# Transformer layer with routed gated experts, two attention blocks and looped feed-forward

A Trainium2 kernel in raw Bass, and a series of changes to it. Each change is traced through the code, then its result is given.

`make_plan` lists the steps of a layer over 1024 tokens in two halves of 512: routed gated units, two attention blocks and two loops over eight experts. Every compute engine walks `PLAN` in order and runs its own part of each step. TensorE steps are numbered, and step n fills PSUM bank n % 8 and then adds one to `pe_filled`. The engine that evacuates the bank adds one to that bank's `bank_read`; `fill` makes step n wait until step n - 8 has been read, and `was_read` makes consumers wait for the evacuated data. DMA semaphores and the named semaphores in `s` order the remaining hand-offs through SBUF.

## The inputs

The reference program's inputs, by name, type and shape:

~~~text
x: float32 [32, 32, 128]
cond_64: float32 [32, 64]
mask_BxS_bf1: bool [32, 32]
L0_cond_wt: float32 [8, 128]
L0_cond_wg: float32 [8, 64]
L0_cond_w_gate: float32 [8, 128, 64]
L0_cond_w_up: float32 [8, 128, 64]
L0_cond_w_down: float32 [8, 64, 128]
L0_cond_sw_gate: float32 [128, 128]
L0_cond_sw_up: float32 [128, 128]
L0_cond_sw_down: float32 [128, 128]
L0_attn_w_qkv: float32 [128, 384]
L0_attn_w_proj: float32 [128, 128]
L0_attn_b_proj: float32 [128]
L0_cond2_g_norm: float32 [128]
L0_cond2_Wq: float32 [128, 1024]
L0_cond2_Wkv: float32 [128, 128]
L0_cond2_q_scale: float32 [64]
L0_cond2_k_scale: float32 [64]
L0_cond2_null_attn_bias: float32 [16]
L0_cond2_w0: float32 [1, 128]
L0_cond2_b0: float32 [128]
L0_cond2_g0: float32 [128]
L0_cond2_w1: float32 [128, 128]
L0_cond2_b1: float32 [128]
L0_cond2_g1: float32 [128]
L0_cond2_w2: float32 [128, 16]
L0_cond2_b2: float32 [16]
L0_cond2_Wout: float32 [1024, 128]
L0_cond2_g_out: float32 [128]
L0_ffn_norm_w: float32 [128]
L0_ffn_router_w: float32 [128, 8]
L0_ffn_w1: float32 [8, 128, 256]
L0_ffn_w3: float32 [8, 128, 256]
L0_ffn_w2: float32 [8, 256, 128]
~~~

## The kernel

This version passes the check below. Parts that the changes do not touch are left out, as marked.

~~~python
from contextlib import ExitStack
import numpy as np
import concourse.bass as bass
from concourse import mybir
F32 = mybir.dt.float32
F32R = mybir.dt.float32r
U8 = mybir.dt.uint8
ALU = mybir.AluOpType
ACT = mybir.ActivationFunctionType
AX_X = mybir.AxisListType.X
P = 128
SEQ = 32
NSEQ = 32
D = 128
TOK = SEQ * NSEQ
HALF = 512
NH = TOK // HALF
TILES = TOK // P
TPH = HALF // P
SPT = P // SEQ
SPH = HALF // SEQ
E = 8
M = 64
PAIRS = E // 2
UNITS = PAIRS + 1
G = 64
F = 256
FC = F // P
LOOPS = 2
AH, AD = 16, 8
AG = 4
CH, CD = 16, 64
HP = CH // 2
KEYS = SEQ + 1
KC = 2 * KEYS
HC = 4 * KC
BANKS = 8
SM_COLS = HP * KC
NEG = -1.0e30
COLS = ["g_norm", "norm_w", "q_scale", "k_scale", "null_k"]
ROWS = [("b_proj", D), ("g_out", D), ("null_bias", CH), ("w0", D), ("b0", D), ("g0", D),
        ("b1", D), ("g1", D), ("b2", CH)]
def offsets(parts):
    at, out = 0, {}
    for name, width in parts:
        out[name] = (at, at + width)
        at += width
    return out, at
CONST_AT, CONST_W = offsets([
    ("ident", P), ("mask_g", AG), ("mask_j", AG), ("mask_v", 4), ("mask_vc", 2), ("ones_pair", 2 * 32),
    ("ones_h2", P), ("toeplitz", 64), ("select", PAIRS * P), ("causal", KEYS), ("rank", E), ("position", 1),
    ("power", 16)])
PACK_A_AT, PACK_A_W = offsets([
    ("wt", E), ("s_gate", P), ("s_up", P), ("gate", PAIRS * P), ("up", PAIRS * P), ("down", PAIRS * D),
    ("s_down", D)])
PACK_B_AT, PACK_B_W = offsets([
    ("wqkv", 3 * D), ("wproj", D), ("cols", len(COLS)), ("wk", CD), ("wv", CD), ("router", E),
    ("rel_w1", D), ("rel_w2", CH)])
PACK_C_AT, PACK_C_W = offsets([("cond", NSEQ), ("wg", E)])
ROW_AT, ROW_W = offsets(ROWS)
def constants():
    c = np.zeros((P, CONST_W), np.float32)
    p = np.arange(P)
    def put(name, a):
        lo, hi = CONST_AT[name]
        c[:a.shape[0], lo:hi] = a.reshape(a.shape[0], hi - lo)
# ... lines 67 to 79 left out
    put("select", np.concatenate([r[:, None] == 2 * u + p // M for u in range(PAIRS)], 1))
    q = p % SEQ
    put("causal", np.concatenate([(np.arange(SEQ) > q[:, None]) * NEG, np.zeros((P, 1))], 1))
    put("rank", np.tile(np.arange(E, 0, -1.0), (P, 1)))
    put("position", q[:, None])
    put("power", np.full((P, 16), -0.5))
    return c
def make_plan():
    def a_units(h):
        for u in (PAIRS, *range(PAIRS)):
            yield from (("ga", h, u), ("ua", h, u))
    def attention_b(h, after):
        first = [[("bs", h, t), ("bv", h, t)] + [("bn", h, t - 1)] * (t > 0) for t in range(TPH)]
        if after is None:
            return [s for part in first for s in part] + [("bn", h, TPH - 1)]
        second = b_second(after)
        out = []
        for t in range(TPH):
            out += second[t] + first[t]
        return out + [("bn", h, TPH - 1)] + [s for part in second[TPH:] for s in part]
    def b_second(h):
        out = []
        for t in range(TPH + 2):
            part = []
            if t < TPH:
                part.append(("bt", h, t))
            if 0 <= t - 1 < TPH:
                part.append(("bp", h, t - 1))
            if 0 <= t - 2 < TPH:
                part.append(("bo", h, t - 2))
            out.append(part)
        return out + [[("ln", h)]]
    def c_first(h):
        yield from (("ln2", h), ("xn", h), ("ck", h))
        for hp in range(HP):
            yield ("cq", h, hp)
        yield from (("ck2", h), ("kT", h), ("ss", h))
        for t in range(TPH):
            yield ("cv", h, t)
        yield ("s2", h)
    def c_second(h):
        for t in range(TPH + 5):
            if t < TPH:
                yield from (("bm", h, t), ("cs", h, t, 0), ("cs", h, t, 1), ("ca", h, t))
            if 0 <= t - 1 < TPH:
                yield ("cm", h, t - 1)
            if 0 <= t - 2 < TPH:
                yield ("cn", h, t - 2)
            if 0 <= t - 3 < TPH:
                yield from (("ct", h, t - 3, 0), ("ct", h, t - 3, 1))
            if 0 <= t - 4 < TPH:
                yield from (("cp", h, t - 4, 0), ("cp", h, t - 4, 1))
            if 0 <= t - 5 < TPH:
                yield ("co", h, t - 5)
    def experts(l, h):
        yield from (("fn", l, h), ("fm", l, h), ("fT", l, h), ("fr", l, h))
        for e in range(E + 1):
            if e < E:
                for f in range(FC):
                    yield from (("g", l, h, e, f), ("u", l, h, e, f))
                    if e == 0 and f == 0:
                        yield ("fw", l, h)
            if e:
                yield ("y", l, h, e - 1)
    plan = [("xT", 0), ("lg", 0), ("xT", 1), ("lg", 1), ("w", 0), *a_units(0), ("w", 1), ("wT", 0)]
    plan += [("wB", 0, u) for u in range(PAIRS)]
    plan += [("rel1",), ("relT1",), ("null",)]
    plan += [*list(a_units(1))[:4], ("yT", 0), *list(a_units(1))[4:], ("wT", 1), ("relM1",), ("relT2",)]
    plan += [("wB", 1, u) for u in range(PAIRS)] + [("relM2",)]
    plan += [("bq", 0), ("bk", 0), *attention_b(0, None), ("yT", 1)]
    plan += [("bias", 0), ("bias", 1), ("split_q", 0), ("split_q", 1)]
    plan += [("bq", 1), ("bk", 1), *attention_b(1, 0)]
    plan += [("split", e) for e in range(E)]
    plan += [s for part in b_second(1) for s in part]
    plan += [*c_first(0)]
    plan += [*c_second(0), *c_first(1), *c_second(1)]
    for l in range(LOOPS):
        for h in range(NH):
            plan += [*experts(l, h)]
            if l == LOOPS - 1:
                plan += [("out", h)]
    return plan
PE_STEPS = {"xT", "lg", "ga", "ua", "wT", "wB", "yT", "relT1", "relM1", "relT2", "relM2", "bias", "null",
            "bq", "bk", "bv", "bs", "bt", "bp", "bo", "xn", "ck", "kT", "cv", "cq", "ss", "s2", "cs", "ct",
            "cp", "co", "fT", "fr", "g", "u", "y"}
PLAN = make_plan()
NUMBER = {s: n for n, s in enumerate(s for s in PLAN if s[0] in PE_STEPS)}
def layer_kernel(nc, x, pack_a, pack_b, pack_c, rows, null_v, key_mask, w_q, w_out, w13, w2, consts, out):
    with ExitStack() as ctx:
        def sb(name, shape, dt=F32):
            return ctx.enter_context(nc.sbuf_tensor(name, shape, dt))
        def sem(name):
            return ctx.enter_context(nc.semaphore(name))
        bank = [ctx.enter_context(nc.psum_tensor(f"bank{i}", [P, 512], F32)) for i in range(BANKS)]
# ... lines 174 to 177 left out
        r_sb = sb("r_sb", [P, ROW_W])
        def const(name, parts=P):
            return c_sb[0:parts, CONST_AT[name][0]:CONST_AT[name][1]]
        def pack_a_at(name):
            return a_sb[:, PACK_A_AT[name][0]:PACK_A_AT[name][1]]
        def pack_b_at(name):
            return b_sb[:, PACK_B_AT[name][0]:PACK_B_AT[name][1]]
        def row(name, parts=P):
            return r_sb[0:parts, ROW_AT[name][0]:ROW_AT[name][1]]
        def column(name):
            n = PACK_B_AT["cols"][0] + COLS.index(name)
            return b_sb[:, n:n + 1]
# ... lines 190 to 207 left out
        SIL, HR = 4, 6
# ... lines 209 to 217 left out
        SMR = 5
# ... lines 219 to 231 left out
        def small(*shape):
            n = int(np.prod(shape))
            a = tiny[:, used[0]:used[0] + n]
            used[0] += n
            if len(shape) == 2:
                return a.rearrange("p (a b) -> p a b", a=shape[0])
            return a
# ... lines 239 to 258 left out
        zvar = small(2 * TPH)
        zr = small(2 * TPH)
        fss = [small(TPH) for _ in range(2)]
        fr = [small(TPH) for _ in range(2)]
        kscale8 = small(1)
        nk = small(4)
        rel = sb("rel", [SEQ, D])
        relT = sb("relT", [P, SEQ])
        rel_s = small(16)
        rel_h = small(CH)
        mask_u8 = sb("mask_u8", [P, TILES * SEQ], U8)
        mneg = sb("mneg", [P, TILES, SEQ])
        d_const, d_a, d_c, d_b, d_row, d_mask, d_null = (
            sem(f"d_{n}") for n in ("const", "a", "c", "b", "row", "mask", "null"))
        d_x = [sem(f"d_x{i}") for i in range(NH)]
        d_wq = [sem(f"d_wq{i}") for i in range(2)]
        d_13 = [sem(f"d_13_{i}") for i in range(4)]
        d_w2, d_wout, d_out = sem("d_w2"), sem("d_wout"), sem("d_out")
        pe_filled = sem("pe_filled")
        bank_read = [sem(f"bank_read{i}") for i in range(BANKS)]
        dve_chain, act_chain, pool_chain = sem("dve_chain"), sem("act_chain"), sem("pool_chain")
        s = {n: sem("s_" + n) for n in (
            "consts_r", "cond", "rt_exp", "wpk", "leaky", "xb", "b_exp", "b_rsum", "p_norm", "var", "rstd", "xn", "n_hi",
            "n_lo", "kss", "rk", "kd", "sq", "ssmm", "rq_sqrt", "rq", "bm", "bias", "c_add", "c_sub", "c_exp",
            "c_rsum", "c_norm", "zvar", "zr", "z", "fss", "fr", "zn", "wq_hi", "wq_lo", "w13_hi", "w13_lo",
            "rel_silu_in", "rel_silu", "relvar", "relr", "null_sq", "null_p", "null_kT", "outrow",
            "kscale", "mneg", "zero")}
        def tokens_of(v, pairs=HP):
            return v.rearrange("p (c n) -> p c n", c=pairs)[:, :, 0:2 * SEQ].rearrange("p c (a k) -> p c a k", a=2)
        def nulls_of(v, pairs=HP):
            return v.rearrange("p (c n) -> p c n", c=pairs)[:, :, 2 * SEQ:KC]
        def over_keys(v, pairs=HP):
            return v.rearrange("p (c a) -> p c a", a=2).unsqueeze(3).broadcast_to([P, pairs, 2, SEQ])
        def bank_of(step):
            return bank[NUMBER[step] % BANKS]
        def filled(eng, step):
            eng.wait_ge(pe_filled, NUMBER[step] + 1)
        def read_out(ins, step):
            ins.then_inc(bank_read[NUMBER[step] % BANKS], 1)
        def was_read(eng, step):
            n = NUMBER[step]
            eng.wait_ge(bank_read[n % BANKS], n // BANKS + 1)
        def order(kind):
            return {st[1:]: n + 1 for n, st in enumerate(st for st in PLAN if st[0] == kind)}
# ... lines 303 to 306 left out
        soft_n = {(st[0], *st[1:]): n for n, st in enumerate(soft)}
        def sm_slot(kind, h, t):
            return soft_n[(kind, h, t)] % SMR
        def sm_user_before(kind, h, t):
            n = soft_n[(kind, h, t)] - SMR
            if n < 0:
                return None
            k, hh, tt = soft[n]
            return ("bt", hh, tt) if k == "bs" else ("ct", hh, tt, 1)
        block = ctx.enter_context(nc.Block())
        @block.sync
        def _(sp):
            sp.dma_start(c_sb[:], consts).then_inc(d_const, 16)
            xv = x.rearrange("(t p) d -> p t d", p=P)
            sp.dma_start(xb[:, 0:TPH], xv[:, 0:TPH]).then_inc(d_x[0], 16)
            sp.dma_start(g_sb[:], pack_c).then_inc(d_c, 16)
            sp.dma_start(a_sb[:], pack_a).then_inc(d_a, 16)
            sp.dma_start(xb[:, TPH:], xv[:, TPH:]).then_inc(d_x[1], 16)
            sp.dma_start(r_sb[:], rows.broadcast_to([P, ROW_W])).then_inc(d_row, 16)
            sp.dma_start(b_sb[:], pack_b).then_inc(d_b, 16)
            for b in range(SPT):
                src = key_mask.rearrange("(t b) k -> b t k", b=SPT)[b:b + 1].broadcast_to([SEQ, TILES, SEQ])
                sp.dma_start(mask_u8[b * SEQ:(b + 1) * SEQ, :].rearrange("p (t k) -> p t k", k=SEQ),
                             src).then_inc(d_mask, 16)
            for n in range(2):
                sp.dma_start(sq[:, n, :], w_q[:, n * 512:(n + 1) * 512]).then_inc(d_wq[n], 16)
            for slot in range(2, 4):
                sp.dma_start(sq[:, slot, :], w13[:, slot - 2, :]).then_inc(d_13[slot], 16)
            sp.dma_start(wout_sb[:].rearrange("p c n -> p (c n)"), w_out).then_inc(d_wout, 16)
            sp.dma_start(w2_sb[:].rearrange("p e f n -> p (e f n)"), w2).then_inc(d_w2, 16)
            for e in range(2, E):
                slot = (e + 2) % 4
                if e < 4:
                    sp.wait_ge(s["wq_lo"], e - 1)
                else:
                    sp.wait_ge(s["w13_lo"], e - 3)
                sp.dma_start(sq[:, slot, :], w13[:, e, :]).then_inc(d_13[slot], 16)
            filled(sp, ("bp", NH - 1, TPH - 1))
            for slot in range(4):
                sp.dma_start(vC[64:66, slot, :, :],
                             null_v.unsqueeze(1).broadcast_to([2, SPT, P])).then_inc(d_null, 16)
            ov = out.rearrange("(t p) d -> p t d", p=P)
            for h in range(NH):
                sp.wait_ge(s["outrow"], h + 1)
                sp.dma_start(ov[:, h * TPH:(h + 1) * TPH], z[:, h * TPH:(h + 1) * TPH]).then_inc(d_out, 16)
            sp.wait_ge(d_out, 16 * NH)
        def split_load(eng, e):
            slot = (e + 2) % 4
            if slot < 2:
                eng.wait_ge(d_13[slot], 16 * (e // 4 + 1))
            else:
                eng.wait_ge(d_13[slot], 16 * (e // 4 + 1))
            return sq[:, slot, :]
        @block.tensor
        def _(pe):
            def fill(step):
                n = NUMBER[step]
                if n >= BANKS:
                    pe.wait_ge(bank_read[n % BANKS], n // BANKS)
                return bank[n % BANKS]
            def done(mm):
                mm.then_inc(pe_filled, 1)
            def three_pass(o, wh, wl, h):
                pe.matmul(o, wh, nTh[:, h, :], start=True, stop=False)
                pe.matmul(o, wl, nTh[:, h, :], start=False, stop=False)
                return pe.matmul(o, wh, nTl[:, h, :], start=False, stop=True)
            pe.wait_ge(d_const, 16)
            for st in PLAN:
                kind, a = st[0], st[1:]
# ... lines 376 to 382 left out
                elif kind == "lg":
                    h, = a
                    pe.wait_ge(d_a, 16)
                    pe.wait_ge(d_c, 16)
                    was_read(pe, ("xT", h))
                    pe.wait_ge(s["cond"], h + 1)
# ... lines 389 to 404 left out
                elif kind == "wB":
                    h, u = a
                    pe.wait_ge(s["consts_r"], 1)
                    was_read(pe, ("wT", h))
                    mm = pe.matmul(o[:], sel_r[:, u * P:(u + 1) * P], wTr[:, h, :], start=True, stop=True)
# ... lines 410 to 416 left out
                elif kind in ("relT1", "relT2"):
                    pe.wait_ge(s["rel_silu"], 1 if kind == "relT1" else 2)
                    mm = pe.transpose(o[:, 0:SEQ], rel[:, :], ident[0:SEQ, 0:SEQ])
                elif kind == "relM1":
                    pe.wait_ge(d_b, 16)
                    was_read(pe, ("relT1",))
                    mm = pe.matmul(o[0:SEQ, 0:D], relT[:, :], pack_b_at("rel_w1"), start=True, stop=True)
                elif kind == "relM2":
                    was_read(pe, ("relT2",))
                    mm = pe.matmul(o[0:SEQ, 0:CH], relT[:, :], pack_b_at("rel_w2"), start=True, stop=True)
                elif kind == "bias":
                    was_read(pe, ("relM2",))
                    for k in range(a[0] * 16, a[0] * 16 + 16):
                        shift = const("toeplitz", SEQ)[:, 31 - k:63 - k]
                        for b in range(SPT):
                            mm = pe.matmul(o[b * SEQ:(b + 1) * SEQ, (k % 16) * CH:(k % 16 + 1) * CH], shift,
                                           rel_h[0:SEQ, :], start=True, stop=True)
                elif kind == "null":
                    pe.wait_ge(s["null_sq"], 1)
                    mm = pe.matmul(o[:, 0:1], const("ones_h2"), nk[:, 0:1], start=True, stop=True)
                elif kind in ("bq", "bk"):
                    h, = a
                    was_read(pe, ("yT", h))
                    pe.wait_ge(d_b, 16)
                    w = wqkv[:, 0:D] if kind == "bq" else wqkv[:, D:2 * D]
                    mm = pe.matmul(o[:], w, xyT[:, h, :], start=True, stop=True)
# ... lines 443 to 480 left out
                elif kind == "xn":
                    h, = a
                    pe.wait_ge(s["xn"], h + 1)
                    for t in range(TPH):
                        mm = pe.transpose(o[:, t * P:(t + 1) * P], z[:, h * TPH + t, :], ident)
# ... lines 486 to 504 left out
                elif kind == "cq":
                    h, hp = a
                    pe.wait_ge(s["n_lo"], n_order[("xn", h)])
                    pe.wait_ge(s["wq_lo"], hp // 4 + 1)
                    mm = three_pass(o[:], wqh[:, hp * P:(hp + 1) * P], wql[:, hp * P:(hp + 1) * P], h)
# ... lines 510 to 542 left out
                elif kind == "cp":
# ... lines 544 to 546 left out
                    was_read(pe, ("cv", h, t))
                    pe.wait_ge(d_null, 16 * 4)
                    p = pT[0:KC, t % 2, :].rearrange("p (c n) -> p c n", c=HP)
                    for i in range(2):
# ... lines 551 to 572 left out
                elif kind in ("g", "u"):
                    l, h, e, f = a
                    pe.wait_ge(s["n_lo"], n_order[("fT", l, h)])
                    pe.wait_ge(s["w13_lo"], e + 1)
                    c0 = f * P + (F if kind == "u" else 0)
# ... lines 578 to 590 left out
        def _(act):
            def copy(o, i, **k):
                return act.activation(o, i, ACT.Copy, **k)
            act.wait_ge(d_const, 16)
            for st in PLAN:
                kind, a = st[0], st[1:]
# ... lines 597 to 599 left out
                elif kind == "lg":
                    h, = a
                    was_read(act, st)
                    act.activation(rt_p[h], rt_p[h], ACT.Exp, scale=0.5).then_inc(s["rt_exp"], 1)
                elif kind == "ga":
                    filled(act, st)
# ... lines 606 to 615 left out
                elif kind in ("rel1", "relM1"):
                    act.wait_ge(s["rel_silu_in"], 1 if kind == "rel1" else 2)
                    act.activation(rel[:, :], rel[:, :], ACT.Silu).then_inc(s["rel_silu"], 1)
                elif kind in ("relT1", "relT2"):
                    filled(act, st)
                    read_out(copy(relT[:, :], bank_of(st)[:, 0:SEQ]), st)
                elif kind == "bq":
                    h, = a
                    filled(act, st)
                    if h:
                        filled(act, ("bs", h - 1, TPH - 1))
                    for g in range(AG):
                        ins = copy(qg[:, g, :], bank_of(st)[:], scale=const("mask_g")[:, g:g + 1])
                    read_out(ins, st)
                elif kind == "bs":
                    h, t = a
                    was_read(act, st)
                    v = sm[:, sm_slot("bs", h, t), 0:HALF]
                    act.activation(v, v, ACT.Exp).then_inc(s["b_exp"], 1)
                elif kind == "bt":
                    h, t = a
                    filled(act, st)
                    n = h * TPH + t
                    if n >= 2:
                        filled(act, ("bp", (n - 2) // TPH, (n - 2) % TPH))
                    read_out(copy(pT[:, t % 2, 0:HALF], bank_of(st)[:]), st)
# ... lines 642 to 704 left out
        def _(pool):
            n_chain = [0]
            def link(ins):
                n_chain[0] += 1
                ins.then_inc(pool_chain, 1)
                pool.wait_ge(pool_chain, n_chain[0])
            power = const("power")
            pool.memset(kTb[:, :, :], 0.0).then_inc(s["zero"], 1)
            pool.wait_ge(d_const, 16)
            for st in PLAN:
                kind, a = st[0], st[1:]
                if kind == "lg":
                    h, = a
                    pool.wait_ge(d_c, 16)
                    if h:
                        filled(pool, ("lg", h - 1))
                    c = g_sb[:, h * SPH:(h + 1) * SPH].unsqueeze(2).broadcast_to([G, SPH, SEQ])
                    pool.tensor_copy(cond_x.rearrange("g (b t) -> g b t", b=SPH), c).then_inc(s["cond"], 1)
                elif kind == "w":
                    h, = a
                    pool.wait_ge(d_row, 16)
                    filled(pool, ("xT", h))
                    v = xb[:, h * TPH:(h + 1) * TPH, :]
# ... lines 728 to 734 left out
                elif kind == "null":
                    was_read(pool, st)
                    pool.tensor_tensor(nk[:, 2:3], nk[:, 1:2], power[:, 0:1], ALU.pow).then_inc(s["null_p"], 1)
                elif kind == "bn":
                    h, t = a
# ... lines 740 to 744 left out
                elif kind == "ln":
                    h, = a
                    pool.wait_ge(s["var"], h + 1)
                    pool.tensor_tensor(rstd[h], rstd[h], power[:, 0:TPH], ALU.pow).then_inc(s["rstd"], 1)
                elif kind == "ck":
                    h, = a
                    pool.wait_ge(s["kss"], h + 1)
                    pool.tensor_tensor(rk, ssk, power[:, 0:TPH], ALU.pow).then_inc(s["rk"], 1)
                elif kind in ("split_q", "split"):
                    if kind == "split_q":
# ... lines 755 to 765 left out
                elif kind == "bm":
                    h, t = a
                    n = h * TPH + t
                    was_read(pool, ("bias", 1))
                    pool.wait_ge(s["bias"], 1)
                    pool.wait_ge(s["mneg"], 1)
                    if n >= 2:
                        pool.wait_ge(s["c_add"], n - 1)
                    if n < 2:
                        pool.tensor_copy(nulls_of(bm[:, n % 2, :]), nulls_of(bias[:, :])).then_inc(s["bm"], 1)
                    keys = mneg[:, n, :].unsqueeze(1).unsqueeze(2).broadcast_to([P, HP, 2, SEQ])
                    pool.tensor_tensor(tokens_of(bm[:, n % 2, :]), tokens_of(bias[:, :]), keys,
                                       ALU.add).then_inc(s["bm"], 1)
                elif kind == "ca":
                    h, t = a
                    n = h * TPH + t + 1
                    was_read(pool, ("cs", h, t, 0))
                    was_read(pool, ("cs", h, t, 1))
                    pool.wait_ge(s["bm"], n + min(n, 2))
                    v = sm[:, sm_slot("ca", h, t), :]
                    pool.tensor_tensor(v, v, bm[:, (n - 1) % 2, :], ALU.add).then_inc(s["c_add"], 1)
                elif kind == "cn":
                    h, t = a
# ... lines 789 to 800 left out
                elif kind == "fn":
                    l, h = a
                    pool.wait_ge(s["fss"], f_order[a])
                    pool.tensor_tensor(fr[h], fss[h], power[:, 0:TPH], ALU.pow).then_inc(s["fr"], 1)
        @block.vector
        def _(dve):
            n_chain = [0]
            def link(ins):
                n_chain[0] += 1
                ins.then_inc(dve_chain, 1)
                dve.wait_ge(dve_chain, n_chain[0])
            def route_start(st, h):
                filled(dve, st)
                lv = bank_of(st)[:, 0:TPH * E].rearrange("p (t e) -> p t e", t=TPH)
                link(dve.tensor_reduce(rt_max, lv, AX_X, ALU.max))
                ins = dve.tensor_tensor(rt_p[h], lv, rt_max.unsqueeze(2).broadcast_to([P, TPH, E]), ALU.subtract)
                read_out(ins, st)
            def over(v):
                return v.unsqueeze(2).broadcast_to([P, TPH, E])
            def route_finish(h, count, eps):
                p, w = rt_p[h], rt_w[h]
                rank = const("rank").unsqueeze(1).broadcast_to([P, TPH, E])
                dve.wait_ge(s["rt_exp"], count)
                link(dve.tensor_reduce(rt_s, p, AX_X, ALU.add))
                link(dve.reciprocal(rt_s, rt_s))
                link(dve.tensor_tensor(p, p, over(rt_s), ALU.mult))
                def best(src, taken):
                    link(dve.tensor_reduce(rt_s, src, AX_X, ALU.max))
                    link(dve.tensor_tensor(rt_a, src, over(rt_s), ALU.is_equal))
                    link(dve.tensor_tensor(rt_a, rt_a, rank, ALU.mult))
                    link(dve.tensor_reduce(rt_s, rt_a, AX_X, ALU.max))
                    link(dve.tensor_tensor(taken, rt_a, over(rt_s), ALU.is_equal))
                best(p, rt_b)
                link(dve.scalar_tensor_tensor(rt_d, rt_b, -2.0, p, ALU.mult, ALU.add))
                best(rt_d, rt_c)
                link(dve.tensor_tensor(rt_b, rt_b, rt_c, ALU.add))
                link(dve.tensor_tensor(rt_b, rt_b, p, ALU.mult))
                link(dve.tensor_reduce(rt_s, rt_b, AX_X, ALU.add))
                link(dve.tensor_scalar(rt_s, rt_s, eps, None, ALU.add))
                link(dve.reciprocal(rt_s, rt_s))
                link(dve.tensor_tensor(w, rt_b, over(rt_s), ALU.mult))
            def rel_norm(src, gain, add, n):
                r = rel[:, :]
                if add is not None:
                    link(dve.tensor_tensor(r, src, row(add, SEQ), ALU.add))
                link(dve.bn_stats(rel_s[0:SEQ, 0:6], r))
                link(dve.bn_aggr(rel_s[0:SEQ, 6:8], rel_s[0:SEQ, 0:6]))
                dve.tensor_scalar(rel_s[0:SEQ, 8:9], rel_s[0:SEQ, 7:8], 1e-5, None, ALU.add).then_inc(s["relvar"], 1)
                dve.wait_ge(s["relr"], n)
                link(dve.tensor_scalar(r, r, rel_s[0:SEQ, 6:7], rel_s[0:SEQ, 9:10], ALU.subtract, ALU.mult))
                dve.tensor_tensor(r, r, row(gain, SEQ), ALU.mult).then_inc(s["rel_silu_in"], 1)
            def split_n(st, h):
                was_read(dve, st)
                dve.tensor_copy(nTh[:, h, :], nT[:, h, :]).then_inc(s["n_hi"], 1)
                dve.wait_ge(s["n_hi"], n_order[st])
                dve.tensor_tensor(nTl[:, h, :], nT[:, h, :], nTh[:, h, :].bitcast(F32),
                                  ALU.subtract).then_inc(s["n_lo"], 1)
            def z_norm(h, t):
                i = h * TPH + t
                dve.wait_ge(s["zr"], i + 1)
                link(dve.tensor_scalar(z[:, i, :], z[:, i, :], zmv[:, i, 0:1], zr[:, i:i + 1], ALU.subtract,
                                       ALU.mult))
                dve.tensor_tensor(z[:, i, :], z[:, i, :], row("g_out"), ALU.mult).then_inc(s["z"], 1)
            def square(h, hp):
                n = h * HP + hp
                was_read(dve, ("cq", h, hp))
                if hp >= 4:
                    dve.wait_ge(s["ssmm"], h * (HP - 1) + hp - 3)
                elif h:
                    filled(dve, ("ss", h - 1))
                else:
                    dve.wait_ge(s["w13_lo"], E)
                v = qT[:, hp, :]
                dve.tensor_tensor(sq[:, hp % 4, :], v, v, ALU.mult).then_inc(s["sq"], 1)
            dve.wait_ge(d_const, 16)
            dve.tensor_copy(sel_r[:, :], const("select", 16)).then_inc(s["consts_r"], 1)
            for st in PLAN:
                kind, a = st[0], st[1:]
                if kind == "lg":
                    route_start(st, a[0])
                elif kind == "w":
                    h, = a
                    route_finish(h, h + 1, 1e-20)
                    link(dve.tensor_copy(rt_hi[:, :, :], rt_w[h]))
                    dve.tensor_copy(wpk[h][:, :, 0:E], rt_hi[:, :, :].bitcast(F32))
                    dve.tensor_tensor(wpk[h][:, :, E:], rt_w[h], rt_hi[:, :, :].bitcast(F32),
                                      ALU.subtract).then_inc(s["wpk"], 1)
                elif kind == "ua":
                    h, u = a
                    n = ga_order[a]
                    was_read(dve, ("ga", h, u))
                    v = sil[:, (n - 1) % SIL, :]
                    dve.scalar_tensor_tensor(v, v, 0.01, v, ALU.mult, ALU.max).then_inc(s["leaky"], 1)
                    filled(dve, st)
                    if h:
                        filled(dve, ("yT", h - 1))
                    dve.wait_ge(s["leaky"], n)
                    read_out(dve.tensor_tensor(hT[:, u, :], v, bank_of(st)[:], ALU.mult), st)
                elif kind == "wB":
                    h, u = a
                    filled(dve, st)
                    was_read(dve, ("ua", h, u))
                    read_out(dve.tensor_tensor(hT[:, u, :], hT[:, u, :], bank_of(st)[:], ALU.mult), st)
                elif kind == "rel1":
                    dve.wait_ge(d_row, 16)
                    link(dve.tensor_scalar(rel[:, :], row("w0", SEQ), const("position", SEQ), None, ALU.mult))
                    rel_norm(rel[:, :], "g0", "b0", 1)
                    dve.wait_ge(d_mask, 16 * SPT)
                    dve.tensor_scalar(mneg[:, :, :], mask_u8[:, :].rearrange("p (t k) -> p t k", k=SEQ),
                                      -NEG, NEG, ALU.mult, ALU.add).then_inc(s["mneg"], 1)
                elif kind == "relM1":
                    filled(dve, st)
                    r = rel[:, :]
                    read_out(dve.tensor_tensor(r, bank_of(st)[0:SEQ, 0:D], row("b1", SEQ), ALU.add), st)
                    was_read(dve, st)
                    rel_norm(r, "g1", None, 2)
                elif kind == "relM2":
                    filled(dve, st)
                    read_out(dve.tensor_tensor(rel_h[0:SEQ, :], bank_of(st)[0:SEQ, 0:CH], row("b2", SEQ), ALU.add),
                             st)
                elif kind == "bias":
# ... lines 922 to 927 left out
                    if a[0] == 1:
                        dve.tensor_copy(nulls_of(bias[:, :]), row("null_bias").rearrange("p (c a) -> p c a", a=2)
                                        ).then_inc(s["bias"], 1)
                elif kind == "null":
                    dve.wait_ge(d_b, 16)
                    dve.tensor_scalar(kscale8[:, :], column("k_scale"), column("q_scale"), 8.0, ALU.mult,
                                      ALU.mult).then_inc(s["kscale"], 1)
                    dve.tensor_tensor(nk[:, 0:1], column("null_k"), column("null_k"),
                                      ALU.mult).then_inc(s["null_sq"], 1)
                    filled(dve, st)
                    ins = dve.tensor_scalar(nk[:, 1:2], bank_of(st)[:, 0:1], 1e-24, None, ALU.max)
                    read_out(ins, st)
                    dve.wait_ge(s["null_p"], 1)
                    dve.wait_ge(s["kscale"], 1)
                    link(dve.tensor_scalar(nk[:, 3:4], column("null_k"), nk[:, 2:3], kscale8[:, :], ALU.mult,
                                           ALU.mult))
                    dve.wait_ge(s["zero"], 1)
                    for h2 in range(2):
                        r = slice(64 * h2, 64 * h2 + 64)
                        dve.tensor_copy(kTb[r, :, 2 * SEQ + h2:2 * SEQ + h2 + 1],
                                        nk[r, 3:4].unsqueeze(1).broadcast_to([64, SPH, 1])).then_inc(s["null_kT"], 1)
                elif kind == "bk":
                    h, = a
                    filled(dve, st)
                    if h:
                        filled(dve, ("bs", h - 1, TPH - 1))
                    for j in range(4):
                        ins = dve.tensor_scalar(kj[:, :, j, :], bank_of(st)[:].rearrange("p (b k) -> p b k", b=SPH),
                                                const("mask_j")[:, j:j + 1], None, ALU.mult)
                    read_out(ins, st)
                elif kind == "bv":
                    h, t = a
                    filled(dve, st)
                    if h:
                        filled(dve, ("bp", h - 1, t))
                    v = vB[:, t, :].rearrange("p (n j d) -> p n j d", j=4, d=AD)
                    pv = bank_of(st)[:, 0:D].rearrange("p (n d) -> p n d", d=AD)
                    n = SPT * AG
                    read_out(dve.tensor_tensor(
                        v, pv.unsqueeze(2).broadcast_to([P, n, 4, AD]),
                        const("mask_v").unsqueeze(1).unsqueeze(3).broadcast_to([P, n, 4, AD]), ALU.mult), st)
                elif kind == "bs":
# ... lines 970 to 997 left out
                elif kind == "ln":
# ... lines 999 to 1003 left out
                    link(ins)
                    dve.tensor_scalar(rstd[h], mean_var[h][:, :, 1], 1e-5, None, ALU.add).then_inc(s["var"], 1)
                elif kind == "ln2":
                    h, = a
                    dve.wait_ge(s["rstd"], h + 1)
                    for t in range(TPH):
                        ins = dve.tensor_scalar(z[:, h * TPH + t, :], xb[:, h * TPH + t, :], mean_var[h][:, t, 0:1],
                                                rstd[h][:, t:t + 1], ALU.subtract, ALU.mult)
                    ins.then_inc(s["xn"], 1)
                elif kind == "xn":
                    split_n(st, a[0])
                elif kind == "ck":
# ... lines 1016 to 1023 left out
                    link(dve.tensor_reduce(ssk, kd[:, :, 0, :], AX_X, ALU.add))
                    dve.tensor_scalar(ssk, ssk, 1e-24, None, ALU.max).then_inc(s["kss"], 1)
                elif kind == "ck2":
                    h, = a
                    dve.wait_ge(s["rk"], h + 1)
                    for i in range(2):
                        ins = dve.tensor_tensor(kd[:, :, i, :], kt[:, :, :], rk.unsqueeze(2).broadcast_to([P, TPH, CD]),
                                                ALU.mult)
                    ins.then_inc(s["kd"], 1)
                elif kind == "cv":
                    h, t = a
# ... lines 1035 to 1177 left out
def kernel(**inputs):
    import concourse.bacc as _bacc
    from concourse.bass_utils import run_bass_kernel_spmd as _run
    def arr(name):
        return np.asarray(inputs[name])
    def pack(table, width, parts, values):
        a = np.zeros((parts, width), np.float32)
        for name, (lo, hi) in table.items():
            a[:, lo:hi] = values[name].reshape(parts, hi - lo)
        return a
    cond = arr("cond_64")
    pairs = lambda w: w.reshape(PAIRS, 2, D, M).transpose(2, 0, 1, 3)
    cols = np.stack([arr("L0_cond2_g_norm"), arr("L0_ffn_norm_w"), np.tile(arr("L0_cond2_q_scale"), 2),
                     np.tile(arr("L0_cond2_k_scale"), 2), np.tile(cond[0], 2)], 1)
# ... lines 1192 to 1217 left out
    args = [nc.dram_tensor(f"in_{k}", v.shape, mybir.dt.from_np(v.dtype), kind="ExternalInput").ap()
            for k, v in arrays.items()]
    out = nc.dram_tensor("out_0", (TOK, D), F32, kind="ExternalOutput").ap()
# ... lines 1221 to 1224 left out
~~~

## The check

Each version is built for the chip and then run in the instruction-level simulator with its race detector on. The run must end, and the outputs must be finite and agree with the reference within bounds. A version can fail by a data race (a PSUM bank conflict among them), a semaphore race, a deadlock, NaN or inf, wrong values, a read of memory that it has not written, or a refusal by the build. The simulator fills memory that was never written with NaN and refuses most reads of bytes that still belong to an earlier tile.

## Change 1, to the kernel above

~~~diff
--- before.py
+++ after.py
@@ -48,8 +48,9 @@
     return out, at
 CONST_AT, CONST_W = offsets([
     ("ident", P), ("mask_g", AG), ("mask_j", AG), ("mask_v", 4), ("mask_vc", 2), ("ones_pair", 2 * 32),
-    ("ones_h2", P), ("toeplitz", 64), ("select", PAIRS * P), ("causal", KEYS), ("rank", E), ("position", 1),
-    ("power", 16)])
+    ("ones_h2", P), ("causal", KEYS), ("rank", E), ("power", 16), ("position", 1), ("toeplitz", 64),
+    ("select", PAIRS * P)])
+WIDE_CONSTS = CONST_AT["position"][0]
 PACK_A_AT, PACK_A_W = offsets([
     ("wt", E), ("s_gate", P), ("s_up", P), ("gate", PAIRS * P), ("up", PAIRS * P), ("down", PAIRS * D),
     ("s_down", D)])
@@ -89,14 +90,16 @@
         for u in (PAIRS, *range(PAIRS)):
             yield from (("ga", h, u), ("ua", h, u))
     def attention_b(h, after):
-        first = [[("bs", h, t), ("bv", h, t)] + [("bn", h, t - 1)] * (t > 0) for t in range(TPH)]
         if after is None:
-            return [s for part in first for s in part] + [("bn", h, TPH - 1)]
+            return [st for t in range(TPH) for st in
+                    [("bs", h, t), ("bv", h, t)] + [("bn", h, t - 1)] * (t > 0)] + [("bn", h, TPH - 1)]
         second = b_second(after)
         out = []
-        for t in range(TPH):
-            out += second[t] + first[t]
-        return out + [("bn", h, TPH - 1)] + [s for part in second[TPH:] for s in part]
+        for t in range(TPH + 2):
+            out += second[t]
+            out += [("bv", h, t - 1)] * (1 <= t <= TPH) + [("bs", h, t)] * (t < TPH)
+            out += [("bn", h, t - 1)] * (1 <= t <= TPH)
+        return out + [st for part in second[TPH + 2:] for st in part]
     def b_second(h):
         out = []
         for t in range(TPH + 2):
@@ -268,8 +271,8 @@
         rel_h = small(CH)
         mask_u8 = sb("mask_u8", [P, TILES * SEQ], U8)
         mneg = sb("mneg", [P, TILES, SEQ])
-        d_const, d_a, d_c, d_b, d_row, d_mask, d_null = (
-            sem(f"d_{n}") for n in ("const", "a", "c", "b", "row", "mask", "null"))
+        d_const, d_low, d_a, d_c, d_b, d_row, d_mask, d_null = (
+            sem(f"d_{n}") for n in ("const", "low", "a", "c", "b", "row", "mask", "null"))
         d_x = [sem(f"d_x{i}") for i in range(NH)]
         d_wq = [sem(f"d_wq{i}") for i in range(2)]
         d_13 = [sem(f"d_13_{i}") for i in range(4)]
@@ -316,14 +319,15 @@
         block = ctx.enter_context(nc.Block())
         @block.sync
         def _(sp):
-            sp.dma_start(c_sb[:], consts).then_inc(d_const, 16)
             xv = x.rearrange("(t p) d -> p t d", p=P)
+            sp.dma_start(c_sb[:, 0:WIDE_CONSTS], consts[:, 0:WIDE_CONSTS]).then_inc(d_const, 16)
             sp.dma_start(xb[:, 0:TPH], xv[:, 0:TPH]).then_inc(d_x[0], 16)
             sp.dma_start(g_sb[:], pack_c).then_inc(d_c, 16)
             sp.dma_start(a_sb[:], pack_a).then_inc(d_a, 16)
             sp.dma_start(xb[:, TPH:], xv[:, TPH:]).then_inc(d_x[1], 16)
             sp.dma_start(r_sb[:], rows.broadcast_to([P, ROW_W])).then_inc(d_row, 16)
             sp.dma_start(b_sb[:], pack_b).then_inc(d_b, 16)
+            sp.dma_start(c_sb[0:SEQ, WIDE_CONSTS:], consts[0:SEQ, WIDE_CONSTS:]).then_inc(d_low, 16)
             for b in range(SPT):
                 src = key_mask.rearrange("(t b) k -> b t k", b=SPT)[b:b + 1].broadcast_to([SEQ, TILES, SEQ])
                 sp.dma_start(mask_u8[b * SEQ:(b + 1) * SEQ, :].rearrange("p (t k) -> p t k", k=SEQ),
@@ -426,6 +430,7 @@
                     mm = pe.matmul(o[0:SEQ, 0:CH], relT[:, :], pack_b_at("rel_w2"), start=True, stop=True)
                 elif kind == "bias":
                     was_read(pe, ("relM2",))
+                    pe.wait_ge(d_low, 16)
                     for k in range(a[0] * 16, a[0] * 16 + 16):
                         shift = const("toeplitz", SEQ)[:, 31 - k:63 - k]
                         for b in range(SPT):
@@ -873,11 +878,13 @@
                 v = qT[:, hp, :]
                 dve.tensor_tensor(sq[:, hp % 4, :], v, v, ALU.mult).then_inc(s["sq"], 1)
             dve.wait_ge(d_const, 16)
-            dve.tensor_copy(sel_r[:, :], const("select", 16)).then_inc(s["consts_r"], 1)
             for st in PLAN:
                 kind, a = st[0], st[1:]
                 if kind == "lg":
                     route_start(st, a[0])
+                    if a[0] == 1:
+                        dve.wait_ge(d_low, 16)
+                        dve.tensor_copy(sel_r[:, :], const("select", 16)).then_inc(s["consts_r"], 1)
                 elif kind == "w":
                     h, = a
                     route_finish(h, h + 1, 1e-20)
@@ -903,6 +910,7 @@
                     read_out(dve.tensor_tensor(hT[:, u, :], hT[:, u, :], bank_of(st)[:], ALU.mult), st)
                 elif kind == "rel1":
                     dve.wait_ge(d_row, 16)
+                    dve.wait_ge(d_low, 16)
                     link(dve.tensor_scalar(rel[:, :], row("w0", SEQ), const("position", SEQ), None, ALU.mult))
                     rel_norm(rel[:, :], "g0", "b0", 1)
                     dve.wait_ge(d_mask, 16 * SPT)
~~~

The change reorders the constant table, loads its `position`, `toeplitz` and `select` columns for 32 partitions by a separate DMA counted on `d_low`, moves the `sel_r` copy to the second `lg` step, and reorders `attention_b`. Two things are to be checked: whether every reader of those columns stays within the loaded partitions and behind `d_low`, and whether each wait in the reordered `attention_b` is met by earlier steps.

`WIDE_CONSTS` is 128 + 4 + 4 + 4 + 2 + 64 + 128 + 33 + 8 + 16 = 391. The `d_const` DMA fills columns 0 to 390 on all partitions, with `causal`, `rank` and `power` among them. The `d_low` DMA fills columns 391 to 967 on partitions 0 to 31. The printed readers there are `const("select", 16)`, `const("toeplitz", SEQ)` and `const("position", SEQ)`, at 16, 32 and 32 partitions. Each stands behind `wait_ge(d_low, 16)` on its own engine, and one DMA issued behind no wait supplies the 16. The `wB` matmuls wait for `consts_r` at 1, which the fourth plan step, `("lg", 1)`, now gives.

In `attention_b(1, 0)`, iteration t emits `second[t]`, `bv(1, t - 1)`, `bs(1, t)` and `bn(1, t - 1)`. The Vector engine's `bv(1, t - 1)` waits for `bp(0, t - 1)`, which `second[t]` has just emitted. The Scalar engine's `bt(0, t)` waits from t = 2 for `bp(0, t - 2)`, emitted in `second[t - 1]`. `ln(0)` is the tail, `second[6:]`. All compute engines walk `PLAN` in this order, so these waits close no circle.

Verdict: it passes the check.

Result: the version passed the check.

## Change 2, on top of change 1

~~~diff
--- before.py
+++ after.py
@@ -632,6 +632,15 @@
                     for g in range(AG):
                         ins = copy(qg[:, g, :], bank_of(st)[:], scale=const("mask_g")[:, g:g + 1])
                     read_out(ins, st)
+                elif kind == "bk":
+                    h, = a
+                    filled(act, st)
+                    if h:
+                        filled(act, ("bs", h - 1, TPH - 1))
+                    for j in range(4):
+                        ins = copy(kj[:, :, j, :], bank_of(st)[:].rearrange("p (b k) -> p b k", b=SPH),
+                                   scale=const("mask_j")[:, j:j + 1])
+                    read_out(ins, st)
                 elif kind == "bs":
                     h, t = a
                     was_read(act, st)
@@ -954,15 +963,6 @@
                         r = slice(64 * h2, 64 * h2 + 64)
                         dve.tensor_copy(kTb[r, :, 2 * SEQ + h2:2 * SEQ + h2 + 1],
                                         nk[r, 3:4].unsqueeze(1).broadcast_to([64, SPH, 1])).then_inc(s["null_kT"], 1)
-                elif kind == "bk":
-                    h, = a
-                    filled(dve, st)
-                    if h:
-                        filled(dve, ("bs", h - 1, TPH - 1))
-                    for j in range(4):
-                        ins = dve.tensor_scalar(kj[:, :, j, :], bank_of(st)[:].rearrange("p (b k) -> p b k", b=SPH),
-                                                const("mask_j")[:, j:j + 1], None, ALU.mult)
-                    read_out(ins, st)
                 elif kind == "bv":
                     h, t = a
                     filled(dve, st)
~~~

The change moves the `bk` step, which scales a PSUM bank by `mask_j` into `kj`, from the Vector engine to the Scalar engine as four scaled copies. Two things are to be checked: whether the readers of `kj` and the next user of the bank are ordered by `bank_read` whichever engine increments it, and whether `kj` is overwritten only after the previous half's `bs` matmuls have read it.

In this plan `bk(0)` is TensorE step 41, so it fills bank 1. `read_out` and `was_read` name only the bank's semaphore and a count, never the engine that reads. The moved step still gives one increment, attached to the fourth copy on the Scalar engine, whose queue the Trainium skill's PSUM page calls strict FIFO. That increment is the sixth on bank 1, after steps 1, 9, 17, 25 and 33. Step 49, `bv(0, 3)`, refills the bank, and `fill` makes it wait for 49 // 8 = 6. The Vector branch is deleted, so no second engine reads the bank and no count is surplus. The signal for finished `kj` keeps its semaphore and its value.

`kj` has no half index, so `bk(1)`, step 54, overwrites what `bs(0, 0)` to `bs(0, 3)` read. These are steps 42, 44, 46 and 48. The Scalar branch keeps `filled(act, ("bs", h - 1, TPH - 1))`, a wait for `pe_filled` at 49. `done` adds one per step and matmuls complete in program order, so all four have finished reading before the first copy writes.

Verdict: it passes the check.

Result: the version passed the check.

## Change 3, on top of change 1

This one passes the check and is taken as given; later changes start from it.

~~~diff
--- before.py
+++ after.py
@@ -121,46 +121,66 @@
             yield ("cv", h, t)
         yield ("s2", h)
     def c_second(h):
+        out = []
         for t in range(TPH + 5):
+            part = []
             if t < TPH:
-                yield from (("bm", h, t), ("cs", h, t, 0), ("cs", h, t, 1), ("ca", h, t))
+                part += [("bm", h, t), ("cs", h, t, 0), ("cs", h, t, 1), ("ca", h, t)]
             if 0 <= t - 1 < TPH:
-                yield ("cm", h, t - 1)
+                part += [("cm", h, t - 1)]
             if 0 <= t - 2 < TPH:
-                yield ("cn", h, t - 2)
+                part += [("cn", h, t - 2)]
             if 0 <= t - 3 < TPH:
-                yield from (("ct", h, t - 3, 0), ("ct", h, t - 3, 1))
+                part += [("ct", h, t - 3, 0), ("ct", h, t - 3, 1)]
             if 0 <= t - 4 < TPH:
-                yield from (("cp", h, t - 4, 0), ("cp", h, t - 4, 1))
+                part += [("cp", h, t - 4, 0), ("cp", h, t - 4, 1)]
             if 0 <= t - 5 < TPH:
-                yield ("co", h, t - 5)
+                part += [("co", h, t - 5)]
+            out.append(part)
+        return out
+    def prepare(l, h):
+        return [("fn", l, h), ("fm", l, h), ("fT", l, h), ("fr", l, h), ("fw", l, h)]
     def experts(l, h):
-        yield from (("fn", l, h), ("fm", l, h), ("fT", l, h), ("fr", l, h))
+        out = []
         for e in range(E + 1):
             if e < E:
                 for f in range(FC):
-                    yield from (("g", l, h, e, f), ("u", l, h, e, f))
-                    if e == 0 and f == 0:
-                        yield ("fw", l, h)
+                    out += [("g", l, h, e, f), ("u", l, h, e, f)]
             if e:
-                yield ("y", l, h, e - 1)
-    plan = [("xT", 0), ("lg", 0), ("xT", 1), ("lg", 1), ("w", 0), *a_units(0), ("w", 1), ("wT", 0)]
+                out += [("y", l, h, e - 1)]
+        return out
+    def flat(parts):
+        return [st for part in parts for st in part]
+    def merge(a, b):
+        at = sorted([((i + 0.5) / len(a), 0, i) for i in range(len(a))] +
+                    [((i + 0.5) / len(b), 1, i) for i in range(len(b))])
+        return [(a, b)[which][i] for _, which, i in at]
+    units = [list(a_units(h)) for h in range(NH)]
+    plan = [("xT", 0), ("lg", 0), ("xT", 1), ("lg", 1), ("w", 0), *units[0], ("w", 1), ("wT", 0)]
     plan += [("wB", 0, u) for u in range(PAIRS)]
-    plan += [("rel1",), ("relT1",), ("null",)]
-    plan += [*list(a_units(1))[:4], ("yT", 0), *list(a_units(1))[4:], ("wT", 1), ("relM1",), ("relT2",)]
-    plan += [("wB", 1, u) for u in range(PAIRS)] + [("relM2",)]
-    plan += [("bq", 0), ("bk", 0), *attention_b(0, None), ("yT", 1)]
-    plan += [("bias", 0), ("bias", 1), ("split_q", 0), ("split_q", 1)]
-    plan += [("bq", 1), ("bk", 1), *attention_b(1, 0)]
-    plan += [("split", e) for e in range(E)]
-    plan += [s for part in b_second(1) for s in part]
-    plan += [*c_first(0)]
-    plan += [*c_second(0), *c_first(1), *c_second(1)]
-    for l in range(LOOPS):
-        for h in range(NH):
-            plan += [*experts(l, h)]
-            if l == LOOPS - 1:
-                plan += [("out", h)]
+    plan += [*units[1][:4], ("yT", 0), *units[1][4:], ("wT", 1)]
+    plan += [("wB", 1, u) for u in range(PAIRS)]
+    plan += [("bq", 0), ("bk", 0), ("yT", 1), *attention_b(0, None)]
+    rel = [("rel1",), ("split_q", 0), ("relT1",), ("relM1",), ("split_q", 1), ("null",), ("relT2",),
+           ("split", 0), ("relM2",), ("split", 1), ("bias", 0), ("split", 2), ("bias", 1)]
+    plan += merge([("bq", 1), ("bk", 1), *attention_b(1, 0)], rel)
+    splits = [("split", e) for e in range(3, E)]
+    plan += merge([("ln2", 0), ("xn", 0), ("ck", 0), *flat(b_second(1))], splits)
+    first = [list(c_first(h)) for h in range(NH)]
+    plan += first[0][3:]
+    second = [c_second(h) for h in range(NH)]
+    plan += flat(second[0][:TPH])
+    plan += merge(flat(second[0][TPH:]), first[1][:-TPH - 1])
+    plan += merge(first[1][-TPH - 1:], prepare(0, 0))
+    body = experts(0, 0)
+    cut = len(body) * 3 // 4
+    plan += merge(body[:cut], flat(second[1])) + merge(body[cut:], prepare(0, 1))
+    for (l, h), after in (((0, 1), (1, 0)), ((1, 0), (1, 1)), ((1, 1), None)):
+        body = experts(l, h)
+        cut = len(body) // 2
+        plan += body[:cut] + (merge(body[cut:], prepare(*after)) if after else body[cut:])
+        if l == LOOPS - 1:
+            plan.append(("out", h))
     return plan
 PE_STEPS = {"xT", "lg", "ga", "ua", "wT", "wB", "yT", "relT1", "relM1", "relT2", "relM2", "bias", "null",
             "bq", "bk", "bv", "bs", "bt", "bp", "bo", "xn", "ck", "kT", "cv", "cq", "ss", "s2", "cs", "ct",
@@ -430,7 +450,6 @@
                     mm = pe.matmul(o[0:SEQ, 0:CH], relT[:, :], pack_b_at("rel_w2"), start=True, stop=True)
                 elif kind == "bias":
                     was_read(pe, ("relM2",))
-                    pe.wait_ge(d_low, 16)
                     for k in range(a[0] * 16, a[0] * 16 + 16):
                         shift = const("toeplitz", SEQ)[:, 31 - k:63 - k]
                         for b in range(SPT):
~~~

## Change 4, on top of change 3

~~~diff
--- before.py
+++ after.py
@@ -160,20 +160,24 @@
     plan += [("wB", 0, u) for u in range(PAIRS)]
     plan += [*units[1][:4], ("yT", 0), *units[1][4:], ("wT", 1)]
     plan += [("wB", 1, u) for u in range(PAIRS)]
-    plan += [("bq", 0), ("bk", 0), ("yT", 1), *attention_b(0, None)]
+    start = attention_b(0, None)
+    at = start.index(("bs", 0, TPH - 1)) + 1
+    plan += [("bq", 0), ("bk", 0), ("yT", 1), *start[:at], ("bq", 1), ("bk", 1), *start[at:]]
     rel = [("rel1",), ("split_q", 0), ("relT1",), ("relM1",), ("split_q", 1), ("null",), ("relT2",),
            ("split", 0), ("relM2",), ("split", 1), ("bias", 0), ("split", 2), ("bias", 1)]
-    plan += merge([("bq", 1), ("bk", 1), *attention_b(1, 0)], rel)
+    plan += [rel[0]] + merge(attention_b(1, 0), rel[1:])
     splits = [("split", e) for e in range(3, E)]
-    plan += merge([("ln2", 0), ("xn", 0), ("ck", 0), *flat(b_second(1))], splits)
+    rest = flat(b_second(1))
+    ahead = 7
+    plan += merge([("ln2", 0), *rest[:ahead], ("xn", 0), ("ck", 0), *rest[ahead:]], splits)
     first = [list(c_first(h)) for h in range(NH)]
+    second = [c_second(h) for h in range(NH)]
     plan += first[0][3:]
-    second = [c_second(h) for h in range(NH)]
     plan += flat(second[0][:TPH])
     plan += merge(flat(second[0][TPH:]), first[1][:-TPH - 1])
     plan += merge(first[1][-TPH - 1:], prepare(0, 0))
     body = experts(0, 0)
-    cut = len(body) * 3 // 4
+    cut = len(body) * 5 // 8
     plan += merge(body[:cut], flat(second[1])) + merge(body[cut:], prepare(0, 1))
     for (l, h), after in (((0, 1), (1, 0)), ((1, 0), (1, 1)), ((1, 1), None)):
         body = experts(l, h)
@@ -450,6 +454,7 @@
                     mm = pe.matmul(o[0:SEQ, 0:CH], relT[:, :], pack_b_at("rel_w2"), start=True, stop=True)
                 elif kind == "bias":
                     was_read(pe, ("relM2",))
+                    pe.wait_ge(d_low, 16)
                     for k in range(a[0] * 16, a[0] * 16 + 16):
                         shift = const("toeplitz", SEQ)[:, 31 - k:63 - k]
                         for b in range(SPT):
@@ -650,6 +655,15 @@
                         filled(act, ("bs", h - 1, TPH - 1))
                     for g in range(AG):
                         ins = copy(qg[:, g, :], bank_of(st)[:], scale=const("mask_g")[:, g:g + 1])
+                    read_out(ins, st)
+                elif kind == "bk":
+                    h, = a
+                    filled(act, st)
+                    if h:
+                        filled(act, ("bs", h - 1, TPH - 1))
+                    for j in range(4):
+                        ins = copy(kj[:, :, j, :], bank_of(st)[:].rearrange("p (b k) -> p b k", b=SPH),
+                                   scale=const("mask_j")[:, j:j + 1])
                     read_out(ins, st)
                 elif kind == "bs":
                     h, t = a
@@ -973,15 +987,6 @@
                         r = slice(64 * h2, 64 * h2 + 64)
                         dve.tensor_copy(kTb[r, :, 2 * SEQ + h2:2 * SEQ + h2 + 1],
                                         nk[r, 3:4].unsqueeze(1).broadcast_to([64, SPH, 1])).then_inc(s["null_kT"], 1)
-                elif kind == "bk":
-                    h, = a
-                    filled(dve, st)
-                    if h:
-                        filled(dve, ("bs", h - 1, TPH - 1))
-                    for j in range(4):
-                        ins = dve.tensor_scalar(kj[:, :, j, :], bank_of(st)[:].rearrange("p (b k) -> p b k", b=SPH),
-                                                const("mask_j")[:, j:j + 1], None, ALU.mult)
-                    read_out(ins, st)
                 elif kind == "bv":
                     h, t = a
                     filled(dve, st)
~~~

The change moves `bq` and `bk` of the second half into the first half's attention, issues `rel1` ahead of the merge, shifts other merge points, restores the `d_low` wait in `bias`, and moves `bk` to the Scalar engine. Two things are to be checked: whether `qg` and `kj` are rewritten only after the last `bs` of the first half, and whether the new plan order lets every engine's waits be met.

In the new plan `bs(0, 3)` is TensorE step 44, `bq(1)` step 45 and `bk(1)` step 46. `qg` and `kj` have no half index, so both steps overwrite operands of the first half. Each Scalar branch waits `filled(act, ("bs", h - 1, TPH - 1))`, which is `pe_filled` at 45. `done` adds one per step and matmuls complete in program order, so every first-half `bs` has read its operands by then. The Vector branch of `bk` is gone, so bank 6 has one reader and one increment for step 46.

`bq(1)` waits for `yT(1)`, step 37. `rel1` stays ahead of `relT1`, which needs `rel_silu` at 1. `rest[:ahead]` is `bt(1,0)`, `bt(1,1)`, `bp(1,0)`, `bt(1,2)`, `bp(1,1)`, `bo(1,0)`, `bt(1,3)`; the Scalar waits of `bt(1,2)` and `bt(1,3)` name the two `bp` steps ahead of them. `ln2(0)` needs `rstd` at 1 from `ln(0)`, which ends `attention_b(1, 0)`. The body of 40 is cut at 25, and all of `second[1]` precedes `prepare(0, 1)`. `d_low` comes from a DMA issued behind no wait. Every compute engine walks `PLAN`, so waits on earlier steps are met.

Verdict: it passes the check.

Result: the version passed the check.

## Change 5, on top of change 3

~~~diff
--- before.py
+++ after.py
@@ -165,15 +165,17 @@
            ("split", 0), ("relM2",), ("split", 1), ("bias", 0), ("split", 2), ("bias", 1)]
     plan += merge([("bq", 1), ("bk", 1), *attention_b(1, 0)], rel)
     splits = [("split", e) for e in range(3, E)]
-    plan += merge([("ln2", 0), ("xn", 0), ("ck", 0), *flat(b_second(1))], splits)
+    rest = flat(b_second(1))
+    ahead = 7
+    plan += merge([("ln2", 0), *rest[:ahead], ("xn", 0), ("ck", 0), *rest[ahead:]], splits)
     first = [list(c_first(h)) for h in range(NH)]
+    second = [c_second(h) for h in range(NH)]
     plan += first[0][3:]
-    second = [c_second(h) for h in range(NH)]
     plan += flat(second[0][:TPH])
     plan += merge(flat(second[0][TPH:]), first[1][:-TPH - 1])
     plan += merge(first[1][-TPH - 1:], prepare(0, 0))
     body = experts(0, 0)
-    cut = len(body) * 3 // 4
+    cut = len(body) * 5 // 8
     plan += merge(body[:cut], flat(second[1])) + merge(body[cut:], prepare(0, 1))
     for (l, h), after in (((0, 1), (1, 0)), ((1, 0), (1, 1)), ((1, 1), None)):
         body = experts(l, h)
@@ -450,6 +452,7 @@
                     mm = pe.matmul(o[0:SEQ, 0:CH], relT[:, :], pack_b_at("rel_w2"), start=True, stop=True)
                 elif kind == "bias":
                     was_read(pe, ("relM2",))
+                    pe.wait_ge(d_low, 16)
                     for k in range(a[0] * 16, a[0] * 16 + 16):
                         shift = const("toeplitz", SEQ)[:, 31 - k:63 - k]
                         for b in range(SPT):
@@ -650,6 +653,15 @@
                         filled(act, ("bs", h - 1, TPH - 1))
                     for g in range(AG):
                         ins = copy(qg[:, g, :], bank_of(st)[:], scale=const("mask_g")[:, g:g + 1])
+                    read_out(ins, st)
+                elif kind == "bk":
+                    h, = a
+                    filled(act, st)
+                    if h:
+                        filled(act, ("bs", h - 1, TPH - 1))
+                    for j in range(4):
+                        ins = copy(kj[:, :, j, :], bank_of(st)[:].rearrange("p (b k) -> p b k", b=SPH),
+                                   scale=const("mask_j")[:, j:j + 1])
                     read_out(ins, st)
                 elif kind == "bs":
                     h, t = a
@@ -973,15 +985,6 @@
                         r = slice(64 * h2, 64 * h2 + 64)
                         dve.tensor_copy(kTb[r, :, 2 * SEQ + h2:2 * SEQ + h2 + 1],
                                         nk[r, 3:4].unsqueeze(1).broadcast_to([64, SPH, 1])).then_inc(s["null_kT"], 1)
-                elif kind == "bk":
-                    h, = a
-                    filled(dve, st)
-                    if h:
-                        filled(dve, ("bs", h - 1, TPH - 1))
-                    for j in range(4):
-                        ins = dve.tensor_scalar(kj[:, :, j, :], bank_of(st)[:].rearrange("p (b k) -> p b k", b=SPH),
-                                                const("mask_j")[:, j:j + 1], None, ALU.mult)
-                    read_out(ins, st)
                 elif kind == "bv":
                     h, t = a
                     filled(dve, st)
~~~

The change puts seven steps of `b_second(1)` between `ln2` and `xn`, moves the cut in the first `experts` body, restores the `d_low` wait in `bias`, and moves `bk` to the Scalar engine. Two things are to be checked: whether writes to `kj` stay ordered against the `bs` matmuls on both sides, and whether the shifted merges keep every step behind the steps that its waits name.

In this plan `bs(0, 0)` to `bs(0, 3)` are TensorE steps 38, 40, 42 and 44, and `bk(1)` is step 47. The Scalar engine's `bk(1)` waits for `pe_filled` at 48 and, through `filled(act, ("bs", h - 1, TPH - 1))`, at 45. Matmuls complete in program order, so the old `kj` has been read before the first copy writes. Towards the next `bs`, the step keeps its one signal: `read_out` on the fourth copy, with the same bank semaphore and count as the Vector code gave. The Vector branch is deleted, so that increment occurs once.

`rest[:ahead]` is `bt(1,0)`, `bt(1,1)`, `bp(1,0)`, `bt(1,2)`, `bp(1,1)`, `bo(1,0)`, `bt(1,3)`. The Scalar waits of the four `bt` steps name `bp(0,2)`, `bp(0,3)`, `bp(1,0)` and `bp(1,1)`, all earlier. `xn(0)` waits on `ln2(0)`, still ahead of it, and `cq(0, hp)` follows in `first[0][3:]`. The body of 40 is cut at 25; `merge` keeps each list's order, and `prepare(0, 1)` starts after the last step of `second[1]`. `d_low` needs only an unguarded DMA. These waits look backwards in `PLAN`.

Verdict: it passes the check.

Result: the version passed the check.

## Change 6, on top of change 3

~~~diff
--- before.py
+++ after.py
@@ -165,15 +165,17 @@
            ("split", 0), ("relM2",), ("split", 1), ("bias", 0), ("split", 2), ("bias", 1)]
     plan += merge([("bq", 1), ("bk", 1), *attention_b(1, 0)], rel)
     splits = [("split", e) for e in range(3, E)]
-    plan += merge([("ln2", 0), ("xn", 0), ("ck", 0), *flat(b_second(1))], splits)
+    rest = flat(b_second(1))
+    ahead = 7
+    plan += merge([("ln2", 0), *rest[:ahead], ("xn", 0), ("ck", 0), *rest[ahead:]], splits)
     first = [list(c_first(h)) for h in range(NH)]
+    second = [c_second(h) for h in range(NH)]
     plan += first[0][3:]
-    second = [c_second(h) for h in range(NH)]
     plan += flat(second[0][:TPH])
     plan += merge(flat(second[0][TPH:]), first[1][:-TPH - 1])
     plan += merge(first[1][-TPH - 1:], prepare(0, 0))
     body = experts(0, 0)
-    cut = len(body) * 3 // 4
+    cut = len(body) * 5 // 8
     plan += merge(body[:cut], flat(second[1])) + merge(body[cut:], prepare(0, 1))
     for (l, h), after in (((0, 1), (1, 0)), ((1, 0), (1, 1)), ((1, 1), None)):
         body = experts(l, h)
@@ -450,6 +452,7 @@
                     mm = pe.matmul(o[0:SEQ, 0:CH], relT[:, :], pack_b_at("rel_w2"), start=True, stop=True)
                 elif kind == "bias":
                     was_read(pe, ("relM2",))
+                    pe.wait_ge(d_low, 16)
                     for k in range(a[0] * 16, a[0] * 16 + 16):
                         shift = const("toeplitz", SEQ)[:, 31 - k:63 - k]
                         for b in range(SPT):
@@ -650,6 +653,15 @@
                         filled(act, ("bs", h - 1, TPH - 1))
                     for g in range(AG):
                         ins = copy(qg[:, g, :], bank_of(st)[:], scale=const("mask_g")[:, g:g + 1])
+                    read_out(ins, st)
+                elif kind == "bk":
+                    h, = a
+                    filled(act, st)
+                    if h:
+                        filled(act, ("bs", h - 1, TPH - 1))
+                    for j in range(4):
+                        ins = copy(kj[:, :, j, :], bank_of(st)[:].rearrange("p (b k) -> p b k", b=SPH),
+                                   scale=const("mask_j")[:, j:j + 1])
                     read_out(ins, st)
                 elif kind == "bs":
                     h, t = a
@@ -929,7 +941,6 @@
                     read_out(dve.tensor_tensor(hT[:, u, :], hT[:, u, :], bank_of(st)[:], ALU.mult), st)
                 elif kind == "rel1":
                     dve.wait_ge(d_row, 16)
-                    dve.wait_ge(d_low, 16)
                     link(dve.tensor_scalar(rel[:, :], row("w0", SEQ), const("position", SEQ), None, ALU.mult))
                     rel_norm(rel[:, :], "g0", "b0", 1)
                     dve.wait_ge(d_mask, 16 * SPT)
~~~

The change shifts two merge points in `make_plan`, adds a `bk` branch to the Scalar engine, restores the `d_low` wait in `bias`, and drops the one in the Vector engine's `rel1`. Two things are to be checked: whether the Vector engine has already waited on `d_low` when `rel1` reads `position`, and whether `kj` as written by the Scalar engine stays ordered against the `bs` matmuls.

The Vector engine executes `dve.wait_ge(d_low, 16)` at `("lg", 1)`, the fourth plan step, and `rel1` comes much later on the same engine. `position` has landed when `rel1` reads it, and the `bias` matmuls have their own wait. The dropped line was redundant.

The diff adds a `bk` branch to the Scalar engine and does not delete the Vector engine's, whose `elif kind == "bk":` is printed in the version it starts from. `bk(0)` is TensorE step 36, in bank 4. With `h` = 0 each engine waits only for `pe_filled` at 37, and neither waits for the other. Both then read all 128 partitions of bank 4 and write the same `kj`. The Trainium skill's PSUM page says that two engines on one bank and quadrant collide, reads included.

Both branches also call `read_out`, so bank 4 counts 6 where step 36 should leave 5, and step 44, `bs(0, 3)`, can refill it once one engine has finished. The unordered reads are met earlier, at `bk(0)` itself: the Scalar read races the Vector read of bank 4.

Verdict: it fails with a data race.

Result: the version failed with a data race.

~~~text
PsumBankConflict: PSUM bank conflict (core 0): Activation READ(bank4) and the earlier DVE READ(bank4) both use PSUM bank 4, partitions 0-31, and nothing orders them: the earlier instruction is DVE instruction #83 and engine Activation is only synchronized with DVE instructions through #73. Two engines may not access one 2048-byte PSUM bank within the same 32-partition quadrant at the same time, reads included and whether or not their bytes overlap (here partitions 0-127 on DVE and 0-127 on Activation): the bank is one single-ported RAM per partition and the hardware does not arbitrate. On trn2 the NEFF runs to completion and NRT reports TRAINIUM_NC_ERROR_TYPE_PSUM_COLLISION (NRT_EXEC_COMPLETED_WITH_ERR, code 1004), a colliding read can return corrupted data and a colliding Activation or DVE write is mostly dropped; measured for every pairing of a PE write, an Activation read or write and a DVE read or write in one block, clean across quadrants and across banks. Order the two with a semaphore wait, or put them on different banks. (neuron-cc's scheduler fences such pairs, in a pass concourse does not run; Tile serializes the accesses to each PSUM bank.)
[cut]
~~~
